# A change to a kernel

A Trainium2 kernel in raw Bass. Each change is traced through the code before it is run; then its result is given, and at the end why.

## The inputs

From the reference program:

~~~python
kernel_name = 'mk_prb_d1_jaxref_r8_b8db9f'
~~~

The reference program's inputs, by name, type and shape:

~~~text
L0_attn_x: float32 [4, 512, 256]
L0_attn_Wq: float32 [256, 256]
L0_attn_Wk: float32 [256, 16]
L0_attn_Wv: float32 [256, 16]
L0_attn_Wo: float32 [256, 256]
L0_attn_bo: float32 [256]
L0_ffn_router_w: float32 [256, 64]
L0_ffn_router_bias: float32 [64]
L0_ffn_wg: float32 [64, 256, 64]
L0_ffn_wu: float32 [64, 256, 64]
L0_ffn_wd: float32 [64, 64, 256]
L0_ffn_swg: float32 [2, 256, 256]
L0_ffn_swu: float32 [2, 256, 256]
L0_ffn_swd: float32 [2, 256, 256]
~~~

## The kernel

This version passes the check below. Parts that the changes do not touch are left out, as marked.

~~~python
import itertools
from contextlib import ExitStack
import numpy as np
import concourse.bass as bass
from concourse import mybir
B, L, D = 4, 512, 256
H, HD = 16, 16
ROT = HD // 4
WINDOW = 64
ROPE_BASE = 10000.0
MASKED = -1.0e9
E, F, TOPK = 64, 64, 4
S, HS = 2, 256
P = 128
NT = B * L // P
TPB = L // P
NC = D // P
QB = P // WINDOW
NBLK = NT * TOPK + E - 1
NQK = (H + 1) * HD
# ... lines 21 to 24 left out
SROWS = len(QPARTS) * HD
MROWS = 2
GT = 2
WE = 2 * NC * F
EPS = 1e-5
def layout_constants():
    pos = np.arange(L, dtype=np.float32)
    inv = np.exp(-np.log(np.float32(ROPE_BASE)) * (np.arange(0, 2 * ROT, 2).astype(np.float32) / np.float32(2 * ROT))).astype(np.float32)
# ... lines 33 to 35 left out
    f32 = {
        "ident": np.eye(P),
# ... lines 38 to 59 left out
    pack = lambda d: ({n: a.shape[1] for n, a in d.items()}, np.concatenate([np.asarray(a, np.float32) for a in d.values()], 1))
    w32, a32 = pack(f32)
    w16, a16 = pack(b16)
    return (w32, a32), (w16, (a16.view(np.uint32) >> 16).astype(np.uint16))
SEMAPHORES = (
    "x0 x1 x2 x3 c32 router wproj c16 bias scattered wsh wshd wo v1_0 v1_1 v1_2 v1_3 placed0 placed1 bo aT_stored0 aT_stored1 "
# ... lines 66 to 72 stand in the diff
).split() + [f"fetched{T}" for T in range(NT - 1)] + [f"last_fetched{k}" for k in range(TOPK)]
def columns(t, widths):
    r, o = {}, 0
    for n, w in widths.items():
        r[n] = t[:, o:o + w]
        o += w
# ... lines 79 to 82 left out
    def take(self, n, dt=mybir.dt.float32):
        wide = dt in (mybir.dt.float32, mybir.dt.int32, mybir.dt.uint32)
        words = n if wide else n // 2
        v = self.t[:, self.o:self.o + words]
        self.o += words
        assert self.o <= self.t.shape[1], (self.o, self.t.shape)
        return v if dt == mybir.dt.float32 else v.bitcast(dt)
def build(nc, x, Wq, Wk, Wv, Wo, bo, router_w, router_bias, wg, wu, wd, swg, swu, swd, c32, c16, w32, w16, out):
# ... lines 91 to 95 left out
    def sb(name, shape, dt=f32):
        return ctx.enter_context(nc.sbuf_tensor(name, shape, dt))
    psum = ctx.enter_context(nc.psum_tensor("bank", [P, 8 * 512], f32))
    bank = [psum[:, i * 512:(i + 1) * 512] for i in range(8)]
    cf, cb = sb("cf", [P, c32.shape[1]]), sb("cb", [P, c16.shape[1]], bf16)
    xnT = sb("xnT", [P, NC, NT * P])
    wall = sb("wall", [P, E * WE])
    wdn = sb("wdn", [P, E // 2 * D])
    xall = sb("xall", [P, NT * TOPK * D])
    spare = sb("spare", [P, 4864])
    bias_sb = sb("bias_sb", [P, E])
    pos_f = sb("pos_f", [P, NT, TOPK])
    slot_i, y_row = sb("slot_i", [P, NT, TOPK], i32), sb("y_row", [P, NT, TOPK], i32)
    gate = sb("gate", [P, NT, TOPK])
    wslice = sb("wslice", [1, 3, P], i32)
    halfmask = sb("halfmask", [P, P])
    small = sb("small", [P, 1152])
    aT_d = nc.dram_tensor("aT_d", (NT, P, D), f32, kind="Internal").ap()
    xs_d = nc.dram_tensor("xs_d", (NT * P * TOPK, D), f32, kind="Internal").ap()
    y_d = nc.dram_tensor("y_d", (NBLK * P, D), f32, kind="Internal").ap()
    k32, k16 = columns(cf, w32), columns(cb, w16)
    ident, identb = k32["ident"], k16["identb"]
    sm = Region(small)
    stats = sm.take(TPB * 6).rearrange("p (t s) -> p t s", s=6)
    mv = sm.take(NT * 2).rearrange("p (t s) -> p t s", s=2)
    var, rstd, newt = sm.take(NT), sm.take(NT), sm.take(NT)
    top8 = sm.take(NT * 8).rearrange("p (t k) -> p t k", k=8)
    arg8 = sm.take(NT * 8, u32).rearrange("p (t k) -> p t k", k=8)
    pick = sm.take(TOPK * NT, bf16).rearrange("p (k t) -> p k t", k=TOPK)
    total, ends, starts, cmp = sm.take(E), sm.take(E), sm.take(2 * E), sm.take(E)
    starts = starts.rearrange("p (i e) -> p i e", i=2)
    blk_expert, unread = sm.take(1), sm.take(1)
    esum, emax = sm.take(NT), sm.take(NT)
    brow = sm.take(2 * P)
    diag, onesf = brow[:, 0:P], brow[:, P:2 * P]
    EG = 8
    GW = EG * WE
    x_b = x.rearrange("b (t p) d -> b p t d", p=P)
    xio = Region(wall[:, 6 * GW:])
    x_in = [xio.take(TPB * D).rearrange("p (t d) -> p t d", d=D) for _ in range(B)]
    early = Region(spare)
    x_n = [early.take(TPB * D).rearrange("p (t d) -> p t d", d=D) for _ in range(B)]
    ar = Region(xall)
    qk = ar.take(NT * NQK).rearrange("p (t h d) -> p t h d", h=H + 1, d=HD)
    ktok = ar.take(NT * (SROWS + MROWS), bf16).rearrange("p (t n) -> p t n", t=NT)
    krope = [ar.take(TPB * ROT).rearrange("p (t d) -> p t d", d=ROT) for _ in range(4)]
    krest = [ar.take(TPB * HD).rearrange("p (t d) -> p t d", d=HD) for _ in range(2)]
    wproj = ar.take(NC * NPROJ).rearrange("p (c n) -> p c n", c=NC)
    qtok = [ar.take(H * SROWS, bf16).rearrange("p (h c d) -> p h c d", h=H, d=HD) for _ in range(2)]
    rope = [ar.take(H * 2 * ROT).rearrange("p (h i d) -> p h i d", h=H, i=2) for _ in range(2)]
    rest = [ar.take(H * HD).rearrange("p (h d) -> p h d", d=HD) for _ in range(2)]
# ... lines 147 to 150 left out
    v0 = ar.take(NT * 32).rearrange("p (t d) -> p t d", d=32)
# ... lines 152 to 160 left out
    logit = rt.take(NT * E).rearrange("p (t e) -> p t e", e=E)
    biased = rt.take(NT * E).rearrange("p (t e) -> p t e", e=E)
# ... lines 163 to 165 left out
    expo = biased
    NX, NB, NY, NW = 8, 3, 6, 4
# ... lines 168 to 179 left out
    GN = GT * P
# ... lines 181 to 185 left out
    aT = af.take(NT * NC * P).rearrange("p (t c n) -> p t c n", t=NT, c=NC)
# ... lines 187 to 189 left out
    th, ah = [af.take(GN) for _ in range(2)], [af.take(GN) for _ in range(2)]
    yk = wall[:, 0:NT * TOPK * D].rearrange("p (t k d) -> p t k d", t=NT, k=TOPK)
    out_t = out.rearrange("b (t p) d -> (b t) p d", p=P)
    small_bank = bank[6]
# ... lines 194 to 198 left out
    last_fill = 1 + 2
    def shared_units():
        for g in range(NT // GT + 1):
            for k in range(FC):
                if g < NT // GT:
                    yield "hidden", g * FC + k
# ... lines 205 to 221 stand in the diff
        done = sum(on_dve(j) == on_dve(i) for j in range(i + 1))
        return (s["y_out_dve"] if on_dve(i) else s["y_out"]), done
    y_bank = lambda i: bank[5 + i % 2][:, 0:D]
    def tensor(pe):
        small_reader, wide_reader = [], []
        def wide_free():
            for sem, n in wide_reader[-1]:
                pe.wait_ge(sem, n)
        def small_free():
            if small_reader:
                sem, n = small_reader[-1]
                pe.wait_ge(sem, n)
        def transpose_x(T):
            b, t = divmod(T, TPB)
            if T == 0:
                pe.wait_ge(s["c32"], 16)
            pe.wait_ge(s["normed"], T + 1)
            if T >= 2:
                pe.wait_ge(s["xT_out"], T - 1)
            pe.transpose(bank[T % 2][:, 0:P], x_n[b][:, t, 0::NC], ident)
            pe.transpose(bank[T % 2][:, P:2 * P], x_n[b][:, t, 1::NC], ident).then_inc(s["x_T"], 1)
        def logits(T):
            if T == 0:
                pe.wait_ge(s["router"], 16)
            pe.wait_ge(s["xT_out"], T + 1)
            for c in range(NC):
                ins = pe.matmul(bank[2 + T // 8][:, T % 8 * E:(T % 8 + 1) * E], xnT[:, c, T * P:(T + 1) * P],
                                wproj[:, c, NQK + HD:], start=c == 0, stop=c == NC - 1)
            ins.then_inc(s["logits"], 1)
# ... lines 251 to 270 stand in the diff
            if i == 0:
                pe.wait_ge(s["q_part"], 3 * T + 3)
            if T or i:
                pe.wait_ge(s["q_out"], 2 * T + i)
            o = bank[4][:, :].bitcast(bf16).rearrange("p (h n) -> p h n", n=P)
            for h in range(8):
                ins = pe.transpose(o[0:SROWS, h, :], qtok[T % 2][:, 8 * i + h, :, :].rearrange("p c d -> p (c d)"), identb)
            ins.then_inc(s["q_T"], 1)
        def stack_k(T):
            pe.wait_ge(s["k_split"], T // TPB + 1)
            small_free()
            pe.transpose(small16[0:SROWS + MROWS, 0:P], ktok[:, T, :], identb).then_inc(s["k_T"], 1)
            small_reader.append((s["k_out"], T + 1))
        def maxima(T, w):
            b, t = divmod(T, TPB)
            at = t * P + w * WINDOW
            if w == 0:
                pe.wait_ge(s["k_out"], T + 1)
                pe.wait_ge(s["q_out"], 2 * T + 2)
# ... lines 290 to 293 left out
            for e in range(2):
                pe.matmul(bank[e][:, :].rearrange("p (g n) -> p g n", g=4), identb, m, start=True, stop=False,
                          skip_group_check=True)
                for g in range(4):
                    h = 2 * (4 * e + g)
                    ins = pe.matmul(bank[e][:, g * P:(g + 1) * P],
                                    qS[0:SROWS, T % NQ, w, h:h + 2, :].rearrange("p g q -> p (g q)"),
                                    kS[0:SROWS, b % 2, at:at + P], start=False, stop=True, skip_group_check=True)
                ins.then_inc(s["by_query"], 1)
        def place(T):
            pe.wait_ge(s["mpart"], 2 * T + 2)
            small_free()
            pe.transpose(small16[0:MROWS * H, 0:P], negmax[T % 2].rearrange("p m n -> p (m n)"),
                         identb).then_inc(s["max_T"], 1)
            small_reader.append((s["max_out"], T + 1))
        def scores(T, w):
            b, t = divmod(T, TPB)
            at = t * P + w * WINDOW
            if w == 0:
                pe.wait_ge(s[f"placed{T % 2}"], (T // 2 + 1) * MROWS * 16)
            m = k16["maskT_first" if t == 0 and w == 0 else "maskT"]
            if T == 0 and w == 0:
                pe.wait_ge(s["biased"], 2)
                pe.wait_ge(s["logit"], 2)
            for e in range(2):
                n = PER_T * T + 2 * w + e
                if n >= 2:
                    pe.wait_ge(s["exp"], n - 1)
                pe.matmul(bank[2 + e][:, :], m, k16["spread"], start=True, stop=False)
                pe.matmul(bank[2 + e][:, :].rearrange("p (g q) -> p g q", g=8), kS[0:SROWS + MROWS, b % 2, at:at + P],
                          qS[0:SROWS + MROWS, T % NQ, w, 8 * e:8 * e + 8, :], start=False,
                          stop=True).then_inc(s["by_key"], 1)
        def weigh(T, w):
            n = QB * T + w
            pe.wait_ge(s["exp"], 2 * n + 2)
            if w == 1:
                v = v0[:, T, :]
            else:
                v = v1[:, T, :]
                if T % TPB == 0:
                    pe.wait_ge(s[f"v1_{T // TPB}"], 32)
                if T:
                    pe.wait_ge(s["o_out"], T)
                else:
                    pe.wait_ge(s["rank_read"], 2)
            for j in range(4):
                ins = pe.matmul(bank[5][32 * j:32 * j + 32, w * 256:(w + 1) * 256], v,
                                probs[n % 2][:, j * 256:(j + 1) * 256], start=True, stop=True)
            ins.then_inc(s["weighted"], 1)
        def tokens(T):
            pe.wait_ge(s["o_out"], T + 1)
            small_free()
            for g in range(4):
                ins = pe.transpose(small_bank[:, g * P:(g + 1) * P], oT[:, g, :], ident)
            ins.then_inc(s["o_T"], 1)
            small_reader.append((s["a_tok"], T + 1))
        def attention(T):
            pe.wait_ge(s["a_tok"], T + 1)
            for c in range(NC):
                ins = pe.transpose(small_bank[:, c * P:(c + 1) * P], a_tok[:, c * P:(c + 1) * P], ident)
            ins.then_inc(s["a_T"], 1)
            small_reader.append((s["aT"], T + 1))
        def rank(i):
            ranks = bank[7 - 2 * i][:, :].rearrange("p (t e) -> p t e", e=E)
            pe.matmul(ranks, k16["before"], member[:, 8 * i:8 * i + 8, :], start=True, stop=False, skip_group_check=True)
            for t in range(7):
                ins = pe.matmul(ranks[:, t + 1:, :], k16["ones"],
                                member[:, 8 * i + t, :].unsqueeze(1).to_broadcast([P, 7 - t, E]),
                                start=False, stop=t == 6, skip_group_check=True)
            ins.then_inc(s["ranked"], 1)
        def routing():
            for _ in range(MEMBERS_AT):
                yield
            pe.wait_ge(s["member"], 1)
            small_free()
            for i in range(2):
                for t in range(8):
                    ins = pe.matmul(small_bank[:, i * E:(i + 1) * E], k16["ones"], member[:, 8 * i + t, :],
                                    start=t == 0, stop=t == 7)
# ... lines 373 to 379 stand in the diff
            for _ in range(SLOTS_AT - MEMBERS_AT - 1):
                yield
            yield
            wide_free()
            pe.wait_ge(s["diag"], 1)
            pe.matmul(bank[7][:, 0:P], onesf, diag, start=True, stop=True).then_inc(s["expert_row"], 1)
            wide_reader.append(((s["wslice"], 1),))
            yield
        def shared():
            banks = [bank[i] for i in (0, 4, 7, 1, 2)]
            reader = [None] * len(banks)
            for n, (kind, i) in enumerate(shared_units()):
# ... lines 392 to 395 left out
                if kind == "hidden":
# ... lines 397 to 400 left out
                    for half in range(2):
                        for c in range(NC):
                            ins = pe.matmul(o[:, half * GN:(half + 1) * GN], wsh[:, c, half, ex, f0:f0 + P],
                                            xnT[:, c, g * GN:(g + 1) * GN], start=c == 0, stop=c == NC - 1)
                    ins.then_inc(s["shared"], 1)
                    reader[n % len(banks)] = (s["hs"], i + 1)
                else:
# ... lines 408 to 413 left out
                    for c in range(NC):
                        pe.matmul(o[:, 0:D], aT[:, T, c, :], wo_sb[:, c, :], start=c == 0, stop=False)
                    pe.wait_ge(s["hs"], (T // GT + 1) * FC)
                    for k in range(FC):
                        ins = pe.matmul(o[:, 0:D], hs[T // GT % 2][:, k, t * P:(t + 1) * P], wshd[:, k, :], start=False,
                                        stop=k == FC - 1)
                    ins.then_inc(s["projected"], 1)
                    reader[n % len(banks)] = (s["based"], T + 1)
        def turn(b):
            pe.wait_ge(s[f"xrow{b % NX}"], (b // NX + 1) * 16)
            if b >= 2:
                pe.wait_ge(s["gT_out"], b - 1)
            elif b == 0:
                pe.wait_ge(s["max"], XT(NT - 1))
            o = bank[7 * (b % 2)]
            for c in range(NC):
                ins = pe.transpose(o[:, c * P:(c + 1) * P], xrow[b % NX][:, c::NC], ident)
            ins.then_inc(s["g_T"], 1)
        block_reg = [[ctx.enter_context(pe.register(f"block{n}_{i}")) for i in range(4)] for n in range(2)]
        def find_block(i):
            if i == 0:
                pe.wait_ge(s["wslice"], 1)
            if i % 4 == 0 and i < NBLK:
                pe.load(block_reg[i // 4 % 2], wslice[0:1, 2, i:i + 4])
        def up(i):
            if i == 0:
                pe.wait_ge(s["exp"], XT(NT - 1))
            pe.wait_ge(s["gT_out"], min(i, XB - 1) + 1)
# ... lines 442 to 445 left out
            for c in range(NC):
                ins = pe.matmul(bank[1 + i % NB][:, 0:P], wcur[i % NW][:, c * 2 * F:(c + 1) * 2 * F],
                                x_half[c][:, bass.ds(o, P)], start=c == 0, stop=c == NC - 1)
            ins.then_inc(s["up"], 1)
        down_reg = [[ctx.enter_context(pe.register(f"down{n}_{i}")) for i in range(4)] for n in range(2)]
        def find_down(i):
            if i % 4 == 0 and i < NBLK:
                pe.load(down_reg[i // 4 % 2], wslice[0:1, 1, i:i + 4])
        def down(i):
            if i == 0:
                pe.wait_ge(s["aT"], NT)
                pe.wait_ge(s["o_out"], NT)
                pe.wait_ge(s["wdn"], LOADS["wdn"])
            pe.wait_ge(s["h"], i + 1)
            if i >= 2:
                sem, n = y_copied(i - 2)
                pe.wait_ge(sem, n)
            o = pe.snap(down_reg[i // 4 % 2][i % 4], min_val=0, max_val=(E // 2 - 1) * D)
            pe.matmul(y_bank(i), hT[i % NB], wdn[:, bass.ds(o, D)], start=True, stop=True).then_inc(s["down"], 1)
        for T in range(NT):
# ... lines 466 to 483 stand in the diff
        for _ in range(FIRST_STEPS):
# ... lines 485 to 525 stand in the diff
            pass
        find_block(0)
        for i in range(NBLK + 4):
            if FIRST <= i < XB:
                turn(i)
# ... lines 531 to 534 left out
            if 1 <= i <= NBLK:
                up(i - 1)
            find_block(i + 1)
        pe.wait_ge(s["q_out"], 2 * NT)
        shared()
    def scalar(act):
        act.dma_start(cf[:, :], c32).then_inc(s["c32"], 16)
        act.dma_start(wproj[:, :, NQK + HD:], rows(router_w)).then_inc(s["router"], 16)
        def root(n):
            ts = slice(NORM[n][0] * TPB, (NORM[n][-1] + 1) * TPB)
            act.wait_ge(s["var"], n + 1)
            act.activation(newt[:, ts], var[:, ts], ACT.Sqrt).then_inc(s["root"], 1)
        def copy_xT(T):
            act.wait_ge(s["x_T"], T + 1)
            act.activation(xnT[:, :, T * P:(T + 1) * P], bank[T % 2][:, 0:D].rearrange("p (c n) -> p c n", c=NC),
                           ACT.Copy).then_inc(s["xT_out"], 1)
# ... lines 551 to 556 stand in the diff
                           ACT.Copy).then_inc(s["logit"], 1)
        def cast(T, part):
            q, qt = qk[:, T, 0:H, :], qtok[T % 2]
            n, first = QPARTS.count(part), QPARTS.index(part)
            if part == 0:
                if T >= 2:
                    act.wait_ge(s["q_T"], 2 * (T - 2) + 2)
                act.wait_ge(s["roped"], T + 1)
            else:
                act.wait_ge(*left(T, part - 1))
            source = q if part == 0 else rest[part - 1]
            act.activation(qt[:, :, first:first + n, :], source.unsqueeze(2).to_broadcast([P, H, n, HD]),
                           ACT.Copy).then_inc(s["q_part"], 1)
        def stack(T, i):
            act.wait_ge(s["q_T"], 2 * T + i + 1)
            if T >= NQ and i == 0:
                act.wait_ge(s["by_key"], XT(T - NQ))
            o = bank[4][:, :].bitcast(bf16).rearrange("p (h n) -> p h n", n=P)
            act.activation(qS[0:SROWS, T % NQ, :, 8 * i:8 * i + 8, :],
                           o[0:SROWS].rearrange("p h (w q) -> p w h q", w=QB), ACT.Copy).then_inc(s["q_out"], 1)
        def scores(T, w):
            n = QB * T + w
            for e in range(2):
                if n >= 2 and e == 0:
                    act.wait_ge(s["weighted"], n - 1)
                act.wait_ge(s["by_key"], 2 * n + e + 1)
                act.activation(probs[n % 2][:, e * 512:(e + 1) * 512], bank[2 + e][:, :], ACT.Exp).then_inc(s["exp"], 1)
        def output(T):
            act.wait_ge(s["weighted"], QB * T + 2)
            if T:
                act.wait_ge(s["o_T"], T)
            act.activation(oT.rearrange("p g (w q) -> p w g q", w=QB),
                           bank[5][:, :].rearrange("p (w g q) -> p w g q", w=QB, g=4), ACT.Copy).then_inc(s["o_out"], 1)
        def attention(T):
            act.wait_ge(s["a_T"], T + 1)
            if T >= 2:
                act.wait_ge(s[f"aT_stored{T % 2}"], T // 2 * 16)
            act.activation(aTb[T % 2], small_bank[:, 0:D].rearrange("p (c n) -> p c n", c=NC), ACT.Copy).then_inc(s["aT"], 1)
        def routing():
            for _ in range(SLOTS_AT + 2):
                yield
            act.wait_ge(s["shifted"], 1)
            act.activation(expo, expo, ACT.Exp).then_inc(s["expo"], 1)
            yield
        def shared():
            banks = [bank[i] for i in (0, 4, 7, 1, 2)]
            for n, (kind, i) in enumerate(shared_units()):
                if kind == "hidden":
# ... lines 605 to 607 left out
                    act.activation(th[i % 2], banks[n % len(banks)][:, 0:GN], ACT.Tanh, scale=0.5).then_inc(s["th"], 1)
        def turn(b):
            if b == 0:
                act.wait_ge(s["q_left_late"], 2 * (NT - LEFT_LATE))
                act.wait_ge(s["q_part"], 3 * NT)
                act.wait_ge(s["k_T"], NT)
            elif b == SCORES_AT:
                act.wait_ge(s["by_key"], XT(NT - 1))
                act.wait_ge(s["weighted"], QB * NT)
                act.wait_ge(s["a_T"], NT)
            act.wait_ge(s["g_T"], b + 1)
            act.activation(xall[:, b * D:(b + 1) * D], bank[7 * (b % 2)][:, 0:D], ACT.Copy).then_inc(s["gT_out"], 1)
        def silu(i):
# ... lines 621 to 623 left out
            act.activation(sg[i % NB][0:F], bank[1 + i % NB][0:F, 0:P], ACT.Silu).then_inc(s["silu"], 1)
        def copy_y(i):
            if on_dve(i):
                return
            act.wait_ge(s["down"], i + 1)
            if i >= NY:
                act.wait_ge(s[f"y{i % NY}"], i // NY * 16)
            act.activation(yb[i % NY], y_bank(i), ACT.Copy).then_inc(s["y_out"], 1)
        act.wait_ge(s["v_fill"], 3)
        act.activation(unread, v0[:, 0, 0:1], ACT.Sqrt)
        root(0)
        for T in range(NT):
            copy_xT(T)
            if T == 1:
# ... lines 638 to 691 stand in the diff
            pass
        for i in range(NBLK + 4):
            if FIRST <= i < XB:
                turn(i)
            if i >= 4:
# ... lines 697 to 702 stand in the diff
        def rs(ins):
            rs_n[0] += 1
            ins.then_inc(s["rs"], 1)
            dve.wait_ge(s["rs"], rs_n[0])
        def moments(b):
# ... lines 708 to 713 left out
        def variance(n):
            ts = slice(NORM[n][0] * TPB, (NORM[n][-1] + 1) * TPB)
            dve.wait_ge(s["moments"], ts.stop)
            dve.tensor_scalar(var[:, ts], mv[:, ts, 1], EPS, None, ALU.add).then_inc(s["var"], 1)
        def scale(n):
            ts = slice(NORM[n][0] * TPB, (NORM[n][-1] + 1) * TPB)
            dve.wait_ge(s["root"], n + 1)
            rs(dve.reciprocal(rstd[:, ts], newt[:, ts]))
            rs(dve.tensor_tensor(newt[:, ts], rstd[:, ts], rstd[:, ts], ALU.mult))
            rs(dve.tensor_tensor(newt[:, ts], newt[:, ts], var[:, ts], ALU.mult))
# ... lines 724 to 731 left out
        def copy_v(T):
            dve.wait_ge(s["proj_qk"], T + 1)
            dve.tensor_copy(v0[:, T, 0:HD], proj_bank(T)[:, NQK:NQK + HD]).then_inc(s["proj_v"], 1)
        def stack(T):
            b, t = divmod(T, TPB)
            dve.wait_ge(s["k_T"], T + 1)
            if t == 0 and b >= 2:
                dve.wait_ge(s["by_key"], XT((b - 1) * TPB - 1))
            dve.tensor_copy(kS[0:SROWS + MROWS, b % 2, WINDOW + t * P:WINDOW + (t + 1) * P],
                            small16[0:SROWS + MROWS, 0:P]).then_inc(s["k_out"], 1)
        def leave(T, part):
            q, qt = qk[:, T, 0:H, :], qtok[T % 2]
            dve.wait_ge(s["q_part"], 3 * T + part + 1)
# ... lines 745 to 748 left out
        def maxima(T, w):
            for e in range(2):
                dve.wait_ge(s["by_query"], PER_T * T + 2 * w + e + 1)
                dve.tensor_reduce(maxf[T % 2][:, w * 8 + 4 * e:w * 8 + 4 * e + 4],
                                  bank[e][:, :].rearrange("p (g n) -> p g n", g=4), AX.X, ALU.max,
# ... lines 754 to 767 left out
        def tokens(T):
            o = small_bank[:, :].rearrange("p (j c) -> p j c", c=2 * HD)
            dve.wait_ge(s["o_T"], T + 1)
            if T:
                dve.wait_ge(s["a_T"], T)
            dve.reciprocal(rden.unsqueeze(2), o[:, :, HD:HD + 1]).then_inc(s["rden"], 1)
            dve.wait_ge(s["rden"], T + 1)
            dve.tensor_tensor(a_tok.rearrange("p (j c) -> p j c", c=HD), o[:, :, 0:HD],
                              rden.unsqueeze(2).to_broadcast([P, H, HD]), ALU.mult).then_inc(s["a_tok"], 1)
        route_n = [0]
        def chain(ins):
            route_n[0] += 1
            ins.then_inc(s["route"], 1)
            dve.wait_ge(s["route"], route_n[0])
        over_tiles = lambda v: v.unsqueeze(1).to_broadcast([P, NT, E])
        over_k = lambda v: v.unsqueeze(2).to_broadcast([P, NT, TOPK])
        def routing():
            dve.wait_ge(s["bias"], 16)
            dve.wait_ge(s["c32"], 16)
            dve.wait_ge(s["c16"], 16)
            for i in range(2):
                ts = slice(8 * i, 8 * i + 8)
# ... lines 790 to 807 stand in the diff
                                        pick[:, k, :].unsqueeze(2).to_broadcast([P, NT, E]), ALU.is_equal))
                yield
            chain(dve.tensor_tensor(member, onehot[:, 0], onehot[:, 1], ALU.add))
            chain(dve.tensor_tensor(member, member, onehot[:, 2], ALU.add))
            dve.tensor_tensor(member, member, onehot[:, 3], ALU.add).then_inc(s["member"], 1)
            yield
# ... lines 814 to 817 left out
            chain(dve.tensor_tensor(total, starts[:, 0, :], starts[:, 1, :], ALU.add))
            chain(dve.tensor_tensor_scan(ends, cmp, total, 0.0, ALU.mult, ALU.add))
            chain(dve.tensor_tensor(total, ends, total, ALU.subtract))
            chain(dve.tensor_tensor(starts[:, 1, :], starts[:, 0, :], total, ALU.add))
            chain(dve.tensor_copy(starts[:, 0, :], total))
            yield
            for i in range(2):
                ranks = bank[7 - 2 * i][:, :].rearrange("p (t e) -> p t e", e=E)
                dve.wait_ge(s["ranked"], i + 1)
                dve.tensor_tensor(biased[:, 8 * i:8 * i + 8, :], ranks,
                                  starts[:, i, :].unsqueeze(1).to_broadcast([P, 8, E]), ALU.add).then_inc(s["rank_read"], 1)
                yield
            dve.wait_ge(s["rank_read"], 2)
            for k in range(TOPK):
                chain(dve.tensor_tensor(product, onehot[:, k], biased, ALU.mult))
                yield
                chain(dve.tensor_reduce(pos_f[:, :, k], product, AX.X, ALU.add))
                yield
            dve.tensor_copy(slot_i[:, :, :], pos_f[:, :, :]).then_inc(s["slots"], 1)
            chain(dve.scalar_tensor_tensor(y_row[:, :, :].rearrange("p t k -> p k t"), pick, float(P),
                                           pos_f[:, :, :].rearrange("p t k -> p k t"), ALU.mult, ALU.add))
            chain(dve.scalar_tensor_tensor(ends, ends, 1.0, k32["ends"], ALU.max, ALU.add))
            chain(dve.tensor_scalar(cmp, ends, k32["row"], None, ALU.is_le))
            chain(dve.tensor_reduce(blk_expert, cmp, AX.X, ALU.add))
            chain(dve.tensor_scalar(blk_expert, blk_expert, float(E - 1), None, ALU.min))
            chain(dve.tensor_scalar(diag, ident, blk_expert, None, ALU.mult))
            dve.memset(onesf, 1.0).then_inc(s["diag"], 1)
            yield
            expert_row = bank[7][:, 0:P]
            dve.wait_ge(s["expert_row"], 1)
            dve.wait_ge(s["diag"], 1)
            chain(dve.tensor_scalar(wslice[0:1, 0, :], expert_row[0:1, :], float(WE), None, ALU.mult))
            chain(dve.tensor_scalar(diag, expert_row, float(E // 2), None, ALU.is_ge))
# ... lines 851 to 857 left out
            dve.wait_ge(s["logit"], 2)
# ... lines 859 to 863 left out
            dve.wait_ge(s["expo"], 1)
# ... lines 865 to 876 left out
        def hidden(i):
            u = bank[1 + i % NB][F:P, 0:P]
            dve.wait_ge(s["silu"], i + 1)
            if i >= NB:
                dve.wait_ge(s["down"], i - NB + 1)
            for half in (slice(0, F), slice(F, P)):
                ins = dve.scalar_tensor_tensor(hT[i % NB][half], u, halfmask[half, i:i + 1], sg[i % NB][0:F],
                                               ALU.mult, ALU.mult)
            ins.then_inc(s["h"], 1)
# ... lines 886 to 892 left out
        def shared():
            banks = [bank[i] for i in (0, 4, 7, 1, 2)]
            for n, (kind, i) in enumerate(shared_units()):
                o = banks[n % len(banks)]
                if kind == "hidden":
                    g, k = divmod(i, FC)
                    dve.wait_ge(s["th"], i + 1)
                    if i >= 2:
                        dve.wait_ge(s["hs"], i - 1)
                    dve.scalar_tensor_tensor(ah[i % 2], th[i % 2], 1.0, o[:, 0:GN], ALU.add, ALU.mult).then_inc(s["ah"], 1)
# ... lines 903 to 934 left out
        scale(1)
        normalize(1, 1)
        moments(3)
        variance(2)
        scale(2)
# ... lines 940 to 965 stand in the diff
            if late:
                leave(T + 2, 0)
# ... lines 968 to 983 stand in the diff
            if i >= 4:
                copy_y(i - 4)
            if i >= 1:
                hidden(i - 1)
        hidden(NBLK - 1)
        shared()
    def gpsimd(pool):
        pool.memset(v0[:, :, :], 1.0).then_inc(s["v_fill"], 1)
        pool.memset(v1[:, :, :], 1.0).then_inc(s["v_fill"], 1)
        pool.wait_ge(s["v_fill"], 2)
        pool.memset(v1[0:WINDOW, :, 0:HD], 0.0).then_inc(s["v_fill"], 1)
# ... lines 995 to 999 left out
        def prep(ins):
            prep_n[0] += 1
            ins.then_inc(s["prep"], 1)
            pool.wait_ge(s["prep"], prep_n[0])
        def prepare_k(b):
            ts = slice(b * TPB, (b + 1) * TPB)
            pool.wait_ge(s["proj_qk"], (b + 1) * TPB)
# ... lines 1007 to 1016 left out
            prep(pool.tensor_scalar(k, k, HD ** -0.5, None, ALU.mult))
            parts = ktok[:, ts, 0:SROWS].rearrange("p t (i d) -> p t i d", d=HD)
            twice = lambda v: v.unsqueeze(2).to_broadcast([P, TPB, 2, HD])
# ... lines 1020 to 1025 left out
        def rotate(T):
            t = T % TPB
            pool.wait_ge(s["proj_qk"], T + 1)
# ... lines 1029 to 1037 left out
        def leave(T, part):
            q, qt = qk[:, T, 0:H, :], qtok[T % 2]
            pool.wait_ge(s["roped"], T + 1)
            pool.wait_ge(s["q_part"], 3 * T + part + 1)
# ... lines 1042 to 1067 left out
        pool.wait_ge(s["c32"], 16)
# ... lines 1069 to 1077 left out
        for T in range(NT + 2):
# ... lines 1079 to 1087 left out
            if T >= 2:
                for _ in range(2 if T == 2 else 5):
                    next(slots, None)
        for _ in slots:
            pass
        for i in range(NBLK):
            pick_weights(i)
        pool.wait_ge(s["weights"], NBLK)
        for i in range(NBLK - NY, NBLK):
            pool.wait_ge(s[f"y{i % NY}"], (i // NY + 1) * 16)
        pool.wait_ge(s["up"], NBLK)
        pool.wait_ge(s["bo"], 16)
        for T in range(NT):
# ... lines 1101 to 1109 left out
    def sync(sp):
        for b in range(B):
            sp.dma_start(x_in[b], x_b[b]).then_inc(s[f"x{b}"], 16)
        def load_experts(groups):
            for i in groups:
                es = slice(i * EG, (i + 1) * EG)
                for g, w in enumerate((wg, wu)):
                    src = w[es].rearrange("e (p c) f -> p c e f", c=NC)
                    for c in range(NC):
                        n = (2 * c + g) * F
                        sp.dma_start(wall_v[:, es, n:n + F], src[:, c]).then_inc(s[f"w{i}"], 16)
                        yield
        col = 0
        for w, n in ((Wq, H * HD), (Wk, HD), (Wv, HD)):
            sp.dma_start(wproj[:, :, col:col + n], rows(w)).then_inc(s["wproj"], 16)
            col += n
        sp.dma_start(cb[:, :].bitcast(mybir.dt.uint16), c16).then_inc(s["c16"], 16)
        sp.dma_start(bias_sb[:, :], router_bias.partition_broadcast(P)).then_inc(s["bias"], 16)
        for _ in load_experts(range(4)):
            pass
# ... lines 1130 to 1136 stand in the diff
        def load_down():
            for j in range(0, E // 2, EG):
                for h in range(2):
                    e = h * E // 2 + j
                    sp.dma_start(wdn_v[h * F:(h + 1) * F, j:j + EG], wd[e:e + EG].rearrange("j f d -> f j d")).then_inc(s["wdn"], 16)
                    yield
        def place(T):
            sp.wait_ge(s["max_out"], T + 1)
            if T >= NQ:
                sp.wait_ge(s["by_key"], XT(T - NQ))
            for i in range(MROWS):
                dst = qS[SROWS + i:SROWS + i + 1, T % NQ, :, :, :].rearrange("o w (g i) q -> o (w g) (i q)", i=2)
                sp.dma_start(dst, negmaxT[T % 2][i * H:(i + 1) * H, :]).then_inc(s[f"placed{T % 2}"], 16)
        def store_aT(T):
            sp.wait_ge(s["aT"], T + 1)
            sp.dma_start(aT_d[T], aTb[T % 2].rearrange("p c n -> p (c n)")).then_inc(s[f"aT_stored{T % 2}"], 16)
        def load_block(b):
            if b == 0:
                sp.wait_ge(s["scattered"], NT * TOPK * 16)
                sp.wait_ge(s["gate"], 1)
            if b >= NX:
                sp.wait_ge(s["g_T"], b - NX + 1)
            sp.dma_start(xrow[b % NX], xs_d[b * P:(b + 1) * P, :]).then_inc(s[f"xrow{b % NX}"], 16)
        sp.wait_ge(s["normed"], NT)
# ... lines 1161 to 1163 left out
        for T in range(NT + 2):
            if T == DOWN_AT:
                sp.wait_ge(s["gate"], 1)
# ... lines 1167 to 1171 left out
            next(loads, None)
            next(loads, None)
# ... lines 1174 to 1178 left out
        def store_y(i):
            sem, n = y_copied(i)
            sp.wait_ge(sem, n)
            sp.dma_start(y_d[i * P:(i + 1) * P, :], yb[i % NY]).then_inc(s[f"y{i % NY}"], 16)
        def load_late():
            sp.wait_ge(s["up"], LATE_AT)
            for g, w in enumerate((swg, swu)):
                for n in range(S):
                    sp.dma_start(wsh[:, :, g, n, :], rows(w[n])).then_inc(s["wsh"], 16)
                    yield
            sp.dma_start(wshd, swd.rearrange("s (k p) d -> p (s k) d", p=P)).then_inc(s["wshd"], 16)
            yield
            heads = Wo.rearrange("(j g e) d -> g j e d", g=4, e=HD)
            for g in range(4):
                r = g % 2 * 4 * HD
                sp.dma_start(wo_sb[r:r + 4 * HD, g // 2, :], heads[g]).then_inc(s["wo"], 16)
                yield
            sp.dma_start(bo_sb, bo.partition_broadcast(P)).then_inc(s["bo"], 16)
# ... lines 1197 to 1207 left out
        for _ in late:
            pass
        sp.wait_ge(s["aT_stored0"], NT // 2 * 16)
        sp.wait_ge(s["aT_stored1"], NT // 2 * 16)
        for b in range(B):
            ts = slice(b * TPB, (b + 1) * TPB)
            sp.dma_start(acc[:, ts, :], x_b[b]).then_inc(s[f"acc{b}"], 16)
            sp.dma_start(aT[:, ts].rearrange("p t c n -> p t (c n)"),
                         aT_d[ts].rearrange("t p n -> p t n")).then_inc(s[f"aT_back{b}"], 16)
        for T in range(NT):
            sp.wait_ge(s["sum"], TOPK * (T + 1))
            sp.dma_start(out_t[T], acc[:, T, :]).then_inc(s["out"], 16)
        sp.wait_ge(s["out"], NT * 16)
# ... lines 1221 to 1231 left out
    (w32, c32), (w16, c16) = layout_constants()
# ... lines 1233 to 1240 left out
~~~

## The check

Each version is built for the chip and then run in the instruction-level simulator with its race detector on. The run must end, and the outputs must be finite and agree with the reference within bounds. A version can fail by a data race, a semaphore race, a deadlock, NaN or inf, wrong values, a read of memory that it has not written, or a refusal by the build. The simulator fills memory that was never written with NaN and refuses most reads of bytes that still belong to an earlier tile.

## Change 1, to the kernel above

~~~diff
--- before.py
+++ after.py
@@ -66,7 +66,7 @@
     "w0 w1 w2 w3 w4 w5 w6 w7 wdn aT_back0 aT_back1 aT_back2 aT_back3 acc0 acc1 acc2 acc3 xrow0 xrow1 xrow2 xrow3 xrow4 xrow5 xrow6 xrow7 y0 y1 y2 y3 y4 y5 out "
     "x_T logits proj q_T k_T by_query max_T by_key weighted o_T a_T shared projected g_T up down "
     "totals ranked expert_row "
-    "root xT_out logit proj_qk expo q_part q_out exp o_out aT th gT_out silu y_out "
+    "root xT_out logit proj_qk early_v expo q_part q_out exp o_out aT th gT_out silu y_out "
     "stats moments var scaled rs normed proj_v biased route member totals_read rank_read slots "
     "q_left_late diag wslice shifted gate k_out max mpart max_out rden a_tok ah hs h y_out_dve based sum "
     "v_fill fill prep roped k_split q_left weights begun "
@@ -205,17 +205,18 @@
                 if g and k % 2:
                     yield "project", (g - 1) * GT + k // 2
     FIRST = 4
-    FIRST_STEPS, ROUTE = 5, ((2, 0, 1, 1, 1), (3, 2, 2, 1, 1), (2, 1, 1, 1, 1))
+    FIRST_STEPS, ROUTE = 9, ((1, 1, 0, 0, 0), (3, 3, 2, 2, 1), (1, 1, 1, 1, 1))
     route_at = lambda T: ROUTE[T] if T < len(ROUTE) else (1, 0, 1, 0, 0)
-    MEMBERS_AT, SLOTS_AT = 10, 22
+    MEMBERS_AT, SLOTS_AT = 11, 23
     NORM = ((0,), (1,), (2, 3))
     LEFT_LATE = 5
     def left(T, part):
         if T < LEFT_LATE:
             return s["q_left"], 2 * T + part + 1
         return s["q_left_late"], 2 * (T - LEFT_LATE) + part + 1
-    PROJECT = 6
-    proj_bank = lambda T: bank[(4, 5, 6, 7, 5)[T] if T < 5 else 7]
+    PROJECT, EARLY_V = 6, 4
+    proj_bank = lambda T: bank[(5, 6, 7, 1, 7, 5)[T] if T < PROJECT else 7]
+    v_copied = lambda T: (s["early_v"], T + 1) if T < EARLY_V else (s["proj_v"], T - EARLY_V + 1)
     on_dve = lambda i: i < XB and i % 3 == 2
     N_Y_ACT = sum(not on_dve(i) for i in range(NBLK))
     def y_copied(i):
@@ -251,20 +252,14 @@
         def project(T):
             if T == 0:
                 pe.wait_ge(s["wproj"], LOADS["wproj"])
-            if T == 4:
-                pe.wait_ge(s["proj_qk"], 2)
-                pe.wait_ge(s["proj_v"], 2)
-            if T == 5:
-                pe.wait_ge(s["proj_qk"], 4)
-                pe.wait_ge(s["proj_v"], 4)
-            if T > 5:
+            if T == 4 or T >= PROJECT:
                 wide_free()
             for c in range(NC):
                 ins = pe.matmul(proj_bank(T)[:, 0:NQK + HD], xnT[:, c, T * P:(T + 1) * P], wproj[:, c, 0:NQK + HD],
                                 start=c == 0, stop=c == NC - 1)
             ins.then_inc(s["proj"], 1)
-            if T >= 5:
-                wide_reader.append(((s["proj_qk"], T + 1), (s["proj_v"], T + 1)))
+            if proj_bank(T) is bank[7]:
+                wide_reader.append(((s["proj_qk"], T + 1), v_copied(T)))
         def stack(T, i):
             if T == 0 and i == 0:
                 pe.wait_ge(s["c16"], 16)
@@ -373,7 +368,7 @@
             ins.then_inc(s["totals"], 1)
             small_reader.append((s["totals_read"], 1))
             wide_free()
-            pe.wait_ge(s["proj_v"], 5)
+            pe.wait_ge(*v_copied(5))
             for i in range(2):
                 rank(i)
             wide_reader.append(((s["rank_read"], 1),))
@@ -466,18 +461,13 @@
             transpose_x(T)
             if T >= 1:
                 logits(T - 1)
-            if T == 2:
-                project(0)
-            if T == 8:
-                project(1)
         logits(NT - 1)
-        for T in range(2, PROJECT):
+        for T in range(EARLY_V):
             project(T)
-            if T == 3:
-                pe.wait_ge(s["proj_qk"], 1)
-                pe.wait_ge(s["proj_v"], 1)
-                stack(0, 0)
+        stack(0, 0)
         stack(0, 1)
+        pe.wait_ge(s["proj_qk"], EARLY_V)
+        pe.wait_ge(s["early_v"], EARLY_V)
         stack_k(0)
         stack_k(1)
         route = routing()
@@ -485,41 +475,47 @@
             next(route)
         for T in range(NT + 2):
             steps = route_at(T)
-            last = 0 < T <= NT
             if T < NT:
                 maxima(T, 0)
+            if T > 1:
+                weigh(T - 2, 1)
+            if T == 0:
+                project(4)
             if T + 1 < NT:
                 stack(T + 1, 0)
-            if T > 1:
-                tokens(T - 2)
-            if last:
-                scores(T - 1, 0)
             for _ in range(steps[0]):
                 next(route, None)
             if T < NT:
                 maxima(T, 1)
+            if T == 0:
+                project(5)
+            elif T + PROJECT < NT:
+                project(T + PROJECT)
+            if T >= NT:
+                turn(2 * (T - NT))
             if T > 1:
-                attention(T - 2)
+                tokens(T - 2)
             if T + 1 < NT:
                 stack(T + 1, 1)
-            if last:
-                scores(T - 1, 1)
             for _ in range(steps[1]):
                 next(route, None)
+            if 0 < T <= NT:
+                scores(T - 1, 0)
             if T < NT:
                 place(T)
-            for _ in range(steps[2]):
-                next(route, None)
-            if T + PROJECT < NT:
-                project(T + PROJECT)
-            if last:
-                weigh(T - 1, 0)
-                weigh(T - 1, 1)
             if T + 2 < NT:
                 stack_k(T + 2)
             if T >= NT:
-                for b in range(2 * (T - NT), 2 * (T - NT) + 2):
-                    turn(b)
+                turn(2 * (T - NT) + 1)
+            if T > 1:
+                attention(T - 2)
+            if T == 0:
+                project(PROJECT)
+            for _ in range(steps[2]):
+                next(route, None)
+            if 0 < T <= NT:
+                scores(T - 1, 1)
+                weigh(T - 1, 0)
             for _ in range(steps[3] + steps[4]):
                 next(route, None)
         for _ in route:
@@ -551,6 +547,8 @@
         def copy_qk(T):
             act.wait_ge(s["proj"], T + 1)
             act.activation(qk[:, T].rearrange("p h d -> p (h d)"), proj_bank(T)[:, 0:NQK], ACT.Copy).then_inc(s["proj_qk"], 1)
+        def copy_v(T):
+            act.activation(v0[:, T, 0:HD], proj_bank(T)[:, NQK:NQK + HD], ACT.Copy).then_inc(s["early_v"], 1)
         def copy_logits(i):
             act.wait_ge(s["biased"], i + 1)
             act.activation(logit[:, 8 * i:8 * i + 8, :], bank[2 + i][:, :].rearrange("p (t e) -> p t e", e=E),
@@ -638,54 +636,57 @@
                 root(1)
             if T == 5:
                 root(2)
-            if T == 3:
-                copy_qk(0)
-            if T == 9:
-                copy_qk(1)
-            if T == 11:
+        for T in range(EARLY_V):
+            copy_qk(T)
+            copy_v(T)
+            if T == 2:
                 cast(0, 0)
-        act.activation(unread, var[:, 0:1], ACT.Exp)
-        copy_qk(2)
-        copy_qk(3)
         cast(0, 1)
         cast(0, 2)
         cast(1, 0)
-        copy_qk(4)
         stack(0, 0)
         cast(1, 1)
-        copy_qk(5)
         stack(0, 1)
         cast(1, 2)
+        act.activation(unread, var[:, 0:1], ACT.Exp)
         for i in range(2):
             copy_logits(i)
         route = routing()
         for _ in range(FIRST_STEPS):
             next(route)
         for T in range(NT + 2):
-            last = 0 < T <= NT
+            if T == 0:
+                copy_qk(4)
+            if T > 1:
+                output(T - 2)
             if T + 1 < NT:
                 stack(T + 1, 0)
             if T + 2 < NT:
                 cast(T + 2, 0)
-            if last:
+            if T == 0:
+                copy_qk(5)
+            if T + 2 < NT:
+                cast(T + 2, 1)
+            if T >= NT:
+                turn(2 * (T - NT))
+            if T + 1 < NT:
+                stack(T + 1, 1)
+            if T + PROJECT < NT and T:
+                copy_qk(T + PROJECT)
+            if 0 < T <= NT:
                 scores(T - 1, 0)
+            if T >= NT:
+                turn(2 * (T - NT) + 1)
             if T > 1:
                 attention(T - 2)
-            if T + 2 < NT:
-                cast(T + 2, 1)
-            if T + 1 < NT:
-                stack(T + 1, 1)
-            if last:
-                scores(T - 1, 1)
+            if T == 0:
+                copy_qk(PROJECT)
             if T + 2 < NT:
                 cast(T + 2, 2)
-            if last:
-                output(T - 1)
-            if T + PROJECT < NT:
-                copy_qk(T + PROJECT)
-            if T >= NT:
-                for b in range(2 * (T - NT), 2 * (T - NT) + 2):
-                    turn(b)
+            if 0 < T <= NT:
+                scores(T - 1, 1)
+            if T == NT:
+                act.activation(unread, var[:, 0:1], ACT.Silu)
             for _ in range(sum(route_at(T))):
                 next(route, None)
         for _ in route:
@@ -697,6 +698,8 @@
                 copy_y(i - 4)
             if 1 <= i <= NBLK:
                 silu(i - 1)
+            if i == NBLK:
+                act.activation(unread, var[:, 0:1], ACT.Tanh)
         shared()
     def vector(dve):
         rs_n = [0]
@@ -790,18 +793,16 @@
                 dve.wait_ge(s["logits"], ts.stop)
                 dve.tensor_tensor(biased[:, ts, :], bank[2 + i][:, :].rearrange("p (t e) -> p t e", e=E),
                                   bias_sb[:, :].unsqueeze(1).to_broadcast([P, 8, E]), ALU.add).then_inc(s["biased"], 1)
-            dve.wait_ge(s["biased"], 2)
-            yield
-            for t in range(NT):
-                ins = dve.max(top8[:, t, :], biased[:, t, :])
-                if t % 8 == 7:
-                    chain(ins)
-                    yield
-            for t in range(NT):
-                ins = dve.max_index(arg8[:, t, :], top8[:, t, :], biased[:, t, :])
-                if t % 8 == 7:
-                    chain(ins)
-                    yield
+                dve.wait_ge(s["biased"], i + 1)
+                yield
+                for t in range(8 * i, 8 * i + 8):
+                    ins = dve.max(top8[:, t, :], biased[:, t, :])
+                chain(ins)
+                yield
+                for t in range(8 * i, 8 * i + 8):
+                    ins = dve.max_index(arg8[:, t, :], top8[:, t, :], biased[:, t, :])
+                chain(ins)
+                yield
             chain(dve.tensor_copy(pick, arg8[:, :, 0:TOPK].rearrange("p t k -> p k t")))
             for k in range(TOPK):
                 chain(dve.tensor_tensor(onehot[:, k], over_tiles(k16["ramp"][:, 0:E]),
@@ -940,26 +941,17 @@
         normalize(2, 2)
         normalize(3, 2)
         route = routing()
-        next(route)
-        copy_v(0)
-        copy_v(1)
-        next(route)
-        next(route)
-        copy_v(2)
-        copy_v(3)
-        next(route)
+        for _ in range(FIRST_STEPS):
+            next(route)
         stack(0)
-        next(route)
-        copy_v(4)
-        copy_v(5)
         for T in range(NT + 2):
             steps = route_at(T)
             if T + 1 < NT:
                 stack(T + 1)
             if T < NT:
                 maxima(T, 0)
-            if T > 1:
-                tokens(T - 2)
+            if T == 0:
+                copy_v(4)
             for _ in range(steps[0]):
                 next(route, None)
             late = LEFT_LATE <= T + 2 < NT
@@ -968,16 +960,22 @@
             if T < NT:
                 maxima(T, 1)
                 split(T)
+            if T == 0:
+                copy_v(5)
+            elif T + PROJECT < NT:
+                copy_v(T + PROJECT)
+            if T > 1:
+                tokens(T - 2)
             for _ in range(steps[1]):
                 next(route, None)
             if late:
                 leave(T + 2, 1)
             if T < NT:
                 place(T)
+            if T == 0:
+                copy_v(PROJECT)
             for _ in range(sum(steps[2:])):
                 next(route, None)
-            if T + PROJECT < NT:
-                copy_v(T + PROJECT)
         for _ in route:
             pass
         for i in range(NBLK):
@@ -1130,7 +1128,7 @@
         sp.wait_ge(s["v_fill"], 3)
         def load_v1(b):
             ts = slice(b * TPB, (b + 1) * TPB)
-            sp.wait_ge(s["proj_v"], (b + 1) * TPB)
+            sp.wait_ge(*v_copied((b + 1) * TPB - 1))
             sp.dma_start(v1[WINDOW:P, ts, 0:HD], v0[0:WINDOW, ts, 0:HD]).then_inc(s[f"v1_{b}"], 16)
             sp.dma_start(v1[0:WINDOW, b * TPB + 1:(b + 1) * TPB, 0:HD],
                          v0[WINDOW:P, b * TPB:(b + 1) * TPB - 1, 0:HD]).then_inc(s[f"v1_{b}"], 16)
~~~

### Trace

1. Hunks in order.
   - Semaphore list: adds `early_v`.
   - Constants: `FIRST_STEPS` 9, new `ROUTE`, `MEMBERS_AT` 11, `SLOTS_AT` 23. `proj_bank` becomes banks 5, 6, 7, 1, 7, 5 for T=0..5, then 7. `v_copied` is new.
   - PE `project`: waits replaced by `wide_free()` at T==4 and T>=6; a reader is appended only for bank 7.
   - PE `routing`: waits on `v_copied(5)`.
   - PE prologue: projects 0..3 after the logits, then `stack`, two waits, `stack_k`.
   - PE main loop: `weigh`, `tokens`, `scores`, `place`, `stack_k`, `attention`, `project` and `turn` are reordered.
   - ACT: `copy_v` on `v0`, new prologue and loop order, dummy `Silu` and `Tanh`.
   - DVE: routing's max and max_index run per half; `copy_v` and `tokens` move.
   - SP: `load_v1` waits on `v_copied`.

2. `early_v` counts. ACT runs `copy_v(T)` for T=0..3, giving 1..4. DVE runs `copy_v` for T=4,5,6 at loop trip 0 and then T+6, so `proj_v` for tile T is T-3. `v_copied(5)` is (`proj_v`, 2) and `v_copied(7)` is (`proj_v`, 4), which match. ACT's `copy_v` reads a bank whose matmul `copy_qk(T)` has already waited for on `proj`. The fill of `v0` is covered by `act.wait_ge(s["v_fill"], 3)`. Closed.

3. Is bank 1 free for `project(3)`? `transpose_x(15)` wrote it, ACT `copy_xT(15)` reads it, and `logits(15)` waits `xT_out` >= 16 earlier on PE. Bank 6 takes `project(1)`; `stack_k(0)` comes after `proj_qk` >= 4 and `early_v` >= 4. Those waits also cover bank 1 before `maxima(0,0)`. `project(4)` in bank 7 waits for `project(2)`'s reader, (`proj_qk`,3) and (`early_v`,3). `project(5)` in bank 5 follows the wait for 4. `project(6)` waits for (`proj_qk`,5) and (`proj_v`,1). All close.

4. Step counts of the routing generators. DVE yields three times per half (6), then four one-hot yields (10), so member is made in call 11. PE has 11 yields and runs `totals` and `rank` in call 12. Nine calls come first and trip 0 adds two, so call 12 is in trip 1, `steps[0]`=3. There PE's `wide_free` wants `proj_qk` 7 and `proj_v` 3, both issued in trip 0 (`copy_qk(PROJECT)`, `copy_v(PROJECT)`). DVE's calls 13 and 14 read the ranks in the same three steps, so `project(7)`, waiting `rank_read` 1, is fed before DVE reaches `copy_v(7)`. The diagonal is made in DVE call 23 and PE uses it in call 24. No deadlock here. Bank 5's ranks are guarded by `rank_read` 2 in `weigh(0,0)`.

5. Splitting of `weigh`. PE's order is weigh(0,0) at the end of trip 1, weigh(0,1) at the start of trip 2, weigh(1,0) at the end of trip 2; the last is weigh(15,1) in trip 17. ACT `output(T-2)` heads trip T and waits `weighted` 2(T-2)+2, given by PE's weigh(T-2,1). That one waits for `exp` 4(T-2)+4, from ACT `scores(T-2,1)` in trip T-1. For `probs`, ACT `scores(T-1,1)` waits `weighted` 2T-2, which is weigh(T-2,1). The order is acyclic and bank 5 is guarded by `o_out`.

6. Does the small bank keep its guard under the new order? Its PE users are `stack_k`, `place`, `tokens`, `attention` and the totals. All but one call `small_free()`. `attention` has only `pe.wait_ge(s["a_tok"], T + 1)` and then transposes into `small_bank[:, c * P:(c + 1) * P]`. That suffices only if the last user of the bank was `tokens`.

7. Old trip T on PE: tokens(T-2), scores, maxima, attention(T-2), then `place(T)` and `stack_k(T+2)`. The last reader before `attention` was `a_tok`, the one it waits for (the routing step between them in trip 2 does not reach the totals, which belong to an earlier call).

8. New trip T: tokens(T-2), `place(T)`, `stack_k(T+2)`, then attention(T-2). Take T=2. `tokens(0)` appends (`a_tok`,1). `place(2)` waits for it, writes the maxima transpose and appends (`max_out`,3). `stack_k(4)` waits `max_out` 3, writes `small16[0:SROWS + MROWS, 0:P]`, raises `k_T` to 5 and appends (`k_out`,5). Then `attention(0)` waits only `a_tok` >= 1, already passed, and writes columns 0..255 of bank 6.

9. Who reads `stack_k(4)`? DVE `stack(4)` waits `k_T` 5 and copies `small16` into `kS`, raising `k_out` to 5. DVE calls `stack(T+1)` at the head of trip T, so this one heads trip 3, after DVE's trip 2 is over. No PE wait between `stack_k(4)` and `attention(0)` implies `k_out` 5: `project(PROJECT)` is only at T==0 and `turn` only at T>=16.

10. Could `small16` lie outside bank 6? Its definition is left out. The shared `small_free`/`small_reader` list, with `tokens` filling all 512 columns of `small_bank`, places it in that bank; banks 0-5 and 7 hold other live data. Even at disjoint columns, the Trainium skill's PSUM page says a TensorE write and a VectorE read of one bank and quadrant at once is a collision, which the chip does not arbitrate.

11. Does `a_T` ordering save it? ACT `attention(0)` waits `a_T` 1 and raises `aT`; PE's next `tokens(1)` waits `aT` 1. Neither makes `attention(0)`'s write wait for DVE's `stack(4)`; PE would usually overwrite the stacked keys first. The same pair recurs for every T from 2 to 13. At T=14 and 15 there is no `stack_k`, and `attention(T-2)` directly follows `place(T)` without waiting `max_out`: a second unordered pair.

12. Remaining places. Only `attention`'s guard changes meaning among the small-bank users. ACT's dummy activations write `unread`, which nothing printed reads. The line giving `SCORES_AT` is left out, so ACT's waits in `turn` cannot be numbered.

13. Weighing: semaphore counts and the early banks close, and no cycle was found. The bank-6 overwrite holds on every schedule from trip 2: a PE write that does not wait for a DVE read. Wrong keys would follow, but the race detector should report the unordered access first. The forecast is a data race in PSUM between `attention` and the DVE `stack` copy.

Verdict before the run: it fails with a data race (chance of passing: 4 in 100).

### Result

The version produced NaN or inf.

~~~text
NonfiniteError: bank has 25 nan elements, 0.1992984693877551%
~~~

## Trying a fix

Steps 8 to 11 found this fault. The 25 elements at 0.1993% give 12544 = 98 x 128, the likely size of the DVE `stack` read of `small16[0:SROWS + MROWS, 0:P]`; fp32 written by `attention`, read as bf16, would yield about that NaN share.

~~~diff
--- before.py
+++ after.py
@@ -502,4 +502,6 @@
             if 0 < T <= NT:
                 scores(T - 1, 0)
+            if T > 1:
+                attention(T - 2)
             if T < NT:
                 place(T)
@@ -508,6 +510,4 @@
             if T >= NT:
                 turn(2 * (T - NT) + 1)
-            if T > 1:
-                attention(T - 2)
             if T == 0:
                 project(PROJECT)
~~~

`attention` again directly follows `tokens` among small-bank users, so its `a_tok` wait suffices; `place` then waits for `aT` and `stack_k` for `max_out`. ACT reaches `attention(T - 2)` without needing PE's `place(T)`, so no cycle appears. Adding `small_free()` in place could deadlock in trip 2 through DVE's wait on `expo`. Left-out SP waits around `turn(0)` remain the main risk. Chance of passing: 86 in 100.

The patched version failed with a data race.

~~~text
RaceCondition: Single-core race (core 0)
READ(small) without proper synchronization with prior op WRITE(small) that updates s_xrow4 to 16, but this READ only waited on s_xrow4 >= 0. The prior op is SDMA packets on HWDGE queue of SP (qSPDynamicHW) engines 0,1,2,3,4,5,6,7,8,9,10,11,12,13,14,15 (#106 on engine 0).
Prior Instruction I-206 :  SP DMACopy out=[dt.float32@small_set:[[1152, 128], [1, 256]]] in=[dt.float32@xs_d_set+131072:[[256, 128], [1, 256]]] queue=qSPDynamicHW mode=Copy oob_is_err=True cce_op=AluOpType.bypass single_packet=False ant_dge_precooked=True  update:S[s_xrow4]+=16
Current Instruction I-6594 : ACT Activation out=[dt.float32@small_set+713:[[1152, 128], [1, 1]]] in=[dt.float32@small_set+56:[[1152, 128], [1, 1]], 0, 1, 0] func=ActivationFunctionType.Silu 
~~~

### A second try, on top of the first

The first fault is gone: the run reached the dummy `Silu` of trip `T == NT`, and a fault it hid shows. The prior `DMACopy` writes 256 columns of `small` from offset 0 and updates `s_xrow4`. The current ACT op reads offset 56, which is `var` (24 for `stats`, 32 for `mv`), without waiting for that load. So `xrow[4]` reuses `small` once `gate` is done, and change 1 added a late read. `unread` is column 713 (360 through `arg8`, 32 for `pick`, 320 for `total` to `cmp`, 1 for `blk_expert`); a further `xrow` buffer likely covers it, so the write needs moving too. The dummy needs storage no load reuses. `bias_sb` is a separate tensor, and ACT has passed `biased` 2, after its printed reads. The late `Tanh` has the same operands and is moved likewise.

~~~diff
--- before.py
+++ after.py
@@ -687,5 +687,5 @@
                 scores(T - 1, 1)
             if T == NT:
-                act.activation(unread, var[:, 0:1], ACT.Silu)
+                act.activation(bias_sb[:, 1:2], bias_sb[:, 0:1], ACT.Silu)
             for _ in range(sum(route_at(T))):
                 next(route, None)
@@ -700,5 +700,5 @@
                 silu(i - 1)
             if i == NBLK:
-                act.activation(unread, var[:, 0:1], ACT.Tanh)
+                act.activation(bias_sb[:, 1:2], bias_sb[:, 0:1], ACT.Tanh)
         shared()
     def vector(dve):
~~~

Column 0 of `bias_sb` is loaded before DVE raises `biased`, which ACT waits for in `copy_logits`, so the dummy read is ordered. Column 1 is written only after DVE's printed reads, and the two columns differ, so `Tanh` never reads what `Silu` wrote. No semaphore count and no space total changes. The risk is a left-out later use of `bias_sb`, or another fault in the reordered turns past trip `NT`. Chance of passing: 82 in 100.

The patched version passed the check.

The passing run confirms the new order at bank 6 and the moved dummies. It does not show that `unread` was hit; that, and `bias_sb` having no later use, rest on left-out lines. The patch cures both faults and keeps the dummies. It gives up running `place` and `stack_k` ahead of `attention`, which still has no `small_free()` and depends on directly following `tokens` in that bank. The `Tanh` edit had no run of its own, and the patched version was not run on a chip.

## Why change 1 failed

A PE write to a shared bank must come after the latest reader of what it overwrites. The kernel's `small_reader` list carries that rule. `attention` does not consult it; the call order protected it before the change, with `attention` after `tokens` and before `place` and `stack_k`. A chip can be harmed: the overwrite can destroy keys before DVE reads them, and the Trainium skill's PSUM page adds that TensorE writing a bank × quadrant while VectorE reads it raises a collision.

The second fault has its own rule: once a load reuses a buffer's bytes, every read through the old views must be ordered before that load or after its completion, even where the value is thrown away, and every write through them before that load or after the last use of the loaded data. Before the change no printed dummy activation touched `small` so late; the last one, `Exp`, stood ahead of the main loop and so before the loads that wait for `gate`.

The trace in hindsight. Steps 6 to 11 reached the real cause of the first failure, including the reader; the message names neither the trip nor the tile. Step 13 went wrong: "the race detector should report the unordered access first". It missed that DVE's wait on `expo` puts `stack(4)` after `attention(0)` in trip 2, so that this read is ordered after the overwrite, and the types were not followed: `small16` is read as bfloat16, while `attention` transposes with the float32 `ident`. Low halves of float32 words read as bfloat16 contain NaN patterns by chance, so NaN in that read was predictable; the count was not, since the line giving `QPARTS` is left out.

Step 12 missed the second fault. It looked only at what the dummy activations write, `unread`, and not at their input `var`, which lies in `small`, nor at a later reuse of that tensor. The reuse stands in left-out lines, so the printed code alone did not show it.

Step 11's second pair, `place(T)` before `attention(T-2)` at T=14 and 15, was not reported by any run. The patched version does not have it: `attention` precedes `place`, whose `small_free()` then waits for `aT`. The counts in steps 2 to 5 hold on a recount. Step 6's list of bank 6's PE users leaves out `project(1)`, which step 3 covers, and `down`, which first waits for `aT` NT; neither changes the finding. Step 13's "holds on every schedule" is true of the missing wait: in trip 2 the keys are overwritten before DVE reads them whatever the timing, since DVE's wait on `expo` puts `stack(4)` after `attention(0)`; from trip 3 on that depends on timing, as step 11's "usually" says.

To carry over. When users of a shared PSUM bank are reordered, check that each one is ordered, by its own wait or by an earlier one, after the bank's latest reader, and not only after the reader that used to come before it; if the overwriting data has another dtype than the reader's view, expect NaN patterns as well as wrong values. Check a dummy instruction's input and output too: neither may lie in bytes that a load may be writing at that point, and the output must not overwrite anything still to be read.
